# A change to a kernel

A Trainium2 kernel in raw Bass. Each change is traced through the code before it is run; then its result is given, and at the end why.

## The inputs

From the reference program:

~~~python
kernel_name = 'mk_conv_seq_d1_conv_nhwc96_r2_b53883'
~~~

The reference program's inputs, by name, type and shape:

~~~text
x: float32 [4, 128, 128, 48]
L0_conv_norm1_g: float32 [48]
L0_conv_norm1_b: float32 [48]
L0_conv_qkv_w: float32 [48, 144]
L0_conv_qkv_b: float32 [144]
L0_conv_proj_w: float32 [48, 48]
L0_conv_proj_b: float32 [48]
L0_conv_rel_bias_table: float32 [225, 3]
L0_conv_norm2_g: float32 [48]
L0_conv_norm2_b: float32 [48]
L0_conv_fc1_w: float32 [48, 192]
L0_conv_fc1_b: float32 [192]
L0_conv_fc2_w: float32 [192, 48]
L0_conv_fc2_b: float32 [48]
~~~

## The kernel

This version passes the check below. Parts that the changes do not touch are left out, as marked.

~~~python
from contextlib import ExitStack
import numpy as np
import concourse.bass as bass
from concourse import mybir
from concourse.alu_op_type import AluOpType as ALU
F32 = mybir.dt.float32
F32R = mybir.dt.float32r
ACT = mybir.ActivationFunctionType
AX = mybir.AxisListType
IMAGES, H, W, C = 4, 128, 128, 48
WIN = 8
TOK = WIN * WIN
HEADS = 3
HD = C // HEADS
HID = 4 * C
SCALE = HD ** -0.5
EPS = 1e-5
STRIPES = IMAGES * H // WIN
BATCHES = STRIPES // 2
QUADS = 8
HALF = 4
C2 = 2 * C
ROW = 2 * WIN * C
REL = 2 * WIN - 1
TABLE = REL * REL
CHUNKS = 2 * HID // 128
MIX = 2 * 2 * HD + 2
GROUPS = 2 * WIN
def swin_block(nc, x, n1g, n1b, qkvw, qkvb, projw, projb, table, n2g, n2b, w1, b1, w2, b2, out):
    with ExitStack() as ctx:
        def sb(name, shape, dtype=F32):
            return ctx.enter_context(nc.sbuf_tensor(name, shape, dtype))
        def ps(name):
            return ctx.enter_context(nc.psum_tensor(name, [128, 512], F32))
        def sem(name):
            return ctx.enter_context(nc.semaphore(name))
# ... lines 37 to 40 left out
        x_in = sb("x_in", [128, ROW])
        stats = sb("stats", [128, GROUPS, 6])
# ... lines 43 to 45 left out
        fourth = sb("fourth", [128, GROUPS])
        centred = sb("centred", [128, GROUPS, C])
        normed = sb("normed", [128, WIN, C2])
        tokens_t = sb("tokens_t", [C2 + 1, QUADS, 2 * TOK])
        q_blocks = sb("q_blocks", [C2, 2, 2, TOK])
        k_blocks = sb("k_blocks", [C2, 2, HEADS, TOK])
        v_blocks = sb("v_blocks", [128, 2, HEADS, MIX])
        neg_max = sb("neg_max", [128, 2 * HEADS], F32R)
        probs = sb("probs", [128, HEADS, 2, TOK])
        probs_t = sb("probs_t", [128, HEADS, 128])
        inv_sum = sb("inv_sum", [128, HEADS, 2])
        heads = sb("heads", [128, 2, HEADS, HD])
        heads_t = sb("heads_t", [C2 + 1, WIN, QUADS * 2 * WIN])
        tokens2_t = sb("tokens2_t", [C2 + 1, 2, HALF * 128])
        hidden = sb("hidden", [128, 2, CHUNKS, HALF * 128])
        wqkv = sb("wqkv", [C2 + 1, 3 * C2])
        wqkv_in = sb("wqkv_in", [C2, 3 * C2])
        wproj = sb("wproj", [C2 + 1, C2])
        wfc1 = sb("wfc1", [C2 + 1, 2 * HID])
        wfc1_in = sb("wfc1_in", [C2, 2 * HID])
        wfc2 = sb("wfc2", [128, CHUNKS, C2])
        fc2_bias = sb("fc2_bias", [128, C])
        gains = sb("gains", [C2, 2])
        shifts = sb("shifts", [C2, 2, C2 + 1])
        bias_row = sb("bias_row", [C2 + 1, 3 * C2 + 2 * HID])
# ... lines 71 to 79 left out
        turn_ps = ps("turn_ps")
        q_ps = ps("q_ps")
        kv_ps = ps("kv_ps")
        scores_ps = [ps("scores_ps0"), ps("scores_ps1")]
        probs_t_ps = ps("probs_t_ps")
        mixed_ps = ps("mixed_ps")
        heads_t_ps = ps("heads_t_ps")
        fc1_ps = [q_ps, kv_ps, probs_t_ps]
        fc2_ps = scores_ps
        zeroed = sem("zeroed")
        weights_in = sem("weights_in")
        weights_ok = sem("weights_ok")
        consts_made = sem("consts_made")
        pool_step = sem("pool_step")
        setup_dve = sem("setup_dve")
        blocks_zeroed = sem("blocks_zeroed")
        bias_mm = sem("bias_mm")
        x_loaded = sem("x_loaded")
        res_loaded = sem("res_loaded")
        stats_ok = sem("stats_ok")
        normed_ok = sem("normed_ok")
        small_step = sem("small_step")
        turned = sem("turned")
        tokens_t_ok = sem("tokens_t_ok")
        q_mm = sem("q_mm")
        kv_mm = sem("kv_mm")
        q_ok = sem("q_ok")
# ... lines 107 to 111 left out
        probs_ok = sem("probs_ok")
        probs_turned = sem("probs_turned")
        probs_t_ok = sem("probs_t_ok")
        mixed_mm = sem("mixed_mm")
        inv_ok = sem("inv_ok")
        heads_ok = sem("heads_ok")
        heads_turned = sem("heads_turned")
        heads_t_ok = sem("heads_t_ok")
        proj_mm = sem("proj_mm")
        x2_ok = sem("x2_ok")
        stats2_ok = sem("stats2_ok")
        normed2_ok = sem("normed2_ok")
        biased2_ok = sem("biased2_ok")
        small2_step = sem("small2_step")
        turned2 = sem("turned2")
        tokens2_t_ok = sem("tokens2_t_ok")
        fc1_mm = sem("fc1_mm")
        hidden_ok = sem("hidden_ok")
        fc2_mm = sem("fc2_mm")
        out_ok = sem("out_ok")
        stored = sem("stored")
        N_WEIGHT_DMAS = 81
        SMALL_STEPS = 10
        def wait(eng, semaphore, count):
            if not (isinstance(count, int) and count <= 0):
                eng.wait_ge(semaphore, count)
        def batches(eng, body):
            body(0, True, False)
            with eng.Fori(1, BATCHES - 1) as n:
                body(n, False, False)
            body(BATCHES - 1, False, True)
        def x2_batch(n):
            return x2[:, bass.ds(n * ROW, ROW)].rearrange("p (a j c) -> p a j c", a=2, j=WIN)
        def x2_half(n, half):
            return x2_batch(n)[:, :, HALF * half:HALF * half + HALF, :].rearrange("p a j c -> p j a c")
        def broadcast(ap, axis, count):
            shape = list(ap.shape)
            shape.insert(axis, count)
            return ap.unsqueeze(axis).to_broadcast(shape)
        block = ctx.enter_context(nc.Block())
        @block.sync
        def _(sp):
            def load_front(n):
                for k in range(QUADS):
                    sp.dma_start(x_in[2 * WIN * k:2 * WIN * k + 2 * WIN, :],
                                 x_front[2 * n + k // HALF, k % HALF]).then_inc(x_loaded, 16)
# ... lines 158 to 160 left out
            def load(dst, src):
                nonlocal count
                sp.dma_start(dst, src).then_inc(weights_in, 16)
                count += 1
            def row(v):
                return v.rearrange("(o n) -> o n", o=1)
            def column(v):
                return v.rearrange("(n o) -> n o", o=1)
# ... lines 169 to 200 left out
            def body(n, first, last):
                if not last:
                    wait(sp, normed_ok, n + 1)
                    load_front(n + 1)
                wait(sp, x2_ok, 2 * n)
                for s in range(2):
                    for a in range(2):
                        sp.dma_start(x2[64 * s:64 * s + 64, bass.ds(n * ROW + a * (ROW // 2), ROW // 2)],
                                     x_back[2 * n + s, a]).then_inc(res_loaded, 16)
# ... lines 210 to 290 left out
                norm_back(n)
        @block.tensor
        def _(pe):
            pe.wait_ge(weights_in, 16 * (N_WEIGHT_DMAS))
            pe.matmul(q_ps[0:C2 + 1, 0:3 * C2], shifts[:, 0, :], wqkv_in[:, :], start=True, stop=True)
            pe.matmul(kv_ps[0:C2 + 1, 0:2 * HID], shifts[:, 1, :], wfc1_in[:, :], start=True, stop=True).then_inc(bias_mm, 1)
            pe.wait_ge(weights_ok, 1)
            def turn_tokens(half, bank):
                for m in range(HALF):
                    mm = pe.transpose(bank[0:C2, 128 * m:128 * m + 128], normed[:, HALF * half + m, :], ident[:, :])
                mm.then_inc(turned, 1)
            def project_qkv(k):
                tokens = tokens_t[:, k, :]
                pe.matmul(q_ps[0:C2, 0:2 * TOK], wqkv[:, 0:C2], tokens, start=True, stop=True).then_inc(q_mm, 1)
                pe.matmul(kv_ps[0:C2, 0:2 * TOK], wqkv[:, C2:2 * C2], tokens, start=True, stop=True)
                pe.matmul(kv_ps[:, 128:128 + C2], tokens, wqkv[:, 2 * C2:3 * C2], start=True, stop=True).then_inc(kv_mm, 1)
            def scores(k):
                bank = scores_ps[k % 2]
                pe.matmul(bank[:, 0:2 * HEADS * TOK], flip_r[:, :], pos[:, :, :].rearrange("p a n -> p (a n)"),
                          start=True, stop=False, skip_group_check=True)
                for a in range(2):
                    at = HEADS * TOK * a
                    mm = pe.matmul(bank[:, at:at + HEADS * TOK], q_blocks[:, a, :, :].rearrange("p b q -> p (b q)"),
                                   k_blocks[:, a, :, :].rearrange("p h t -> p (h t)"),
                                   start=False, stop=False, skip_group_check=True)
                mm.then_inc(scores_mm, 1)
            def less_max(k):
                pe.matmul(scores_ps[k % 2][:, 0:2 * HEADS * TOK].rearrange("p (r t) -> p r t", t=TOK), ident_r[:, :],
                          broadcast(neg_max[:, :], 2, TOK),
                          start=False, stop=True, skip_group_check=True).then_inc(less_max_mm, 1)
            def turn_probs():
                for h in range(HEADS):
                    mm = pe.transpose(probs_t_ps[:, 128 * h:128 * h + 128],
                                      probs[:, h, :, :].rearrange("p a t -> p (a t)"), ident[:, :])
                mm.then_inc(probs_turned, 1)
            def mix(k):
                for h in range(HEADS):
                    mm = pe.matmul(mixed_ps[:, MIX * h:MIX * h + MIX], probs_t[:, h, :], v_blocks[:, k % 2, h, :],
                                   start=True, stop=True)
                mm.then_inc(mixed_mm, 1)
            def turn_heads():
                pe.transpose(heads_t_ps[0:C2, 0:128], heads[:, :, :, :].rearrange("p a h d -> p (a h d)"),
                             ident[:, :]).then_inc(heads_turned, 1)
            def project_heads(half):
                for m in range(HALF):
                    mm = pe.matmul(turn_ps[:, C2 * m:C2 * m + C2], heads_t[:, HALF * half + m, :], wproj[:, :],
                                   start=True, stop=True)
                mm.then_inc(proj_mm, 1)
            def body(n, first, last):
                g0 = QUADS * n
                for k in range(QUADS):
                    if k == 2 and not first:
                        wait(pe, heads_t_ok, g0)
                        project_heads(0)
                    wait(pe, q_ok, g0 + k + 1)
                    wait(pe, k_ok, g0 + k + 1)
                    wait(pe, probs_ok, g0 + k - 1)
                    scores(k)
                    if k == 2 and not first:
                        wait(pe, x2_ok, 2 * n - 1)
                        project_heads(1)
                    if not (first and k < 2):
                        wait(pe, heads_ok, g0 + k - 1)
                        wait(pe, heads_t_ok, g0 + k - 2)
                        if k == 7 and not last:
                            wait(pe, tokens_t_ok, 2 * n + 4)
                        turn_heads()
                    if not (last and k == QUADS - 1):
                        if k == QUADS - 1:
                            wait(pe, tokens_t_ok, 2 * n + 4)
                        wait(pe, v_ok, g0 + k + 1)
                        project_qkv((k + 1) % QUADS)
                    wait(pe, max_ok, g0 + k + 1)
                    less_max(k)
                    if not (first and k == 0):
                        wait(pe, probs_t_ok, g0 + k)
                        wait(pe, heads_ok, g0 + k - 1)
                        mix((k - 1) % 2)
                    wait(pe, probs_ok, g0 + k + 1)
                    turn_probs()
                    if k == 6 and not last:
                        wait(pe, normed_ok, n + 2)
                        wait(pe, x2_ok, 2 * n)
                        turn_tokens(0, turn_ps)
                        wait(pe, heads_t_ok, g0 + k - 1)
                        turn_tokens(1, heads_t_ps)
            pe.wait_ge(consts_made, 1)
            pe.wait_ge(normed_ok, 1)
            turn_tokens(0, turn_ps)
            turn_tokens(1, heads_t_ps)
            pe.wait_ge(tokens_t_ok, 2)
            project_qkv(0)
            batches(pe, body)
            total = QUADS * BATCHES
            pe.wait_ge(heads_ok, total - 1)
            pe.wait_ge(heads_t_ok, total - 2)
            turn_heads()
            pe.wait_ge(probs_t_ok, total)
            mix(1)
            pe.wait_ge(heads_ok, total)
            pe.wait_ge(heads_t_ok, total - 1)
            turn_heads()
            pe.wait_ge(heads_t_ok, total)
            project_heads(0)
            pe.wait_ge(x2_ok, 2 * BATCHES - 1)
            project_heads(1)
            def turn_tokens2(half):
                for m in range(HALF):
                    mm = pe.transpose(turn_ps[0:C2, 128 * m:128 * m + 128], normed[:, HALF * half + m, :], ident[:, :])
                mm.then_inc(turned2, 1)
            def fc1(r, half):
                for chunk in range(CHUNKS):
                    wait(pe, hidden_ok, CHUNKS * (r - 1) + chunk + 1)
                    pe.matmul(fc1_ps[chunk][:, :], wfc1[:, 128 * chunk:128 * chunk + 128], tokens2_t[:, half, :],
                              start=True, stop=True).then_inc(fc1_mm, 1)
            def fc2(half):
                for m in range(HALF):
                    for chunk in range(CHUNKS):
                        mm = pe.matmul(fc2_ps[half][:, C2 * m:C2 * m + C2],
                                       hidden[:, half, chunk, 128 * m:128 * m + 128], wfc2[:, chunk, :],
                                       start=(chunk == 0), stop=(chunk == CHUNKS - 1))
                mm.then_inc(fc2_mm, 1)
            def back(n, first, last):
                for half in range(2):
                    r = 2 * n + half
                    wait(pe, tokens2_t_ok, r + 1)
                    fc1(r, half)
                    if not (last and half == 1):
                        if half == 1:
                            wait(pe, normed2_ok, n + 2)
                        turn_tokens2(1 - half)
                    if not (first and half == 0):
                        wait(pe, hidden_ok, CHUNKS * r)
                        wait(pe, out_ok, r - 2)
                        fc2(1 - half)
# ... lines 426 to 432 left out
        @block.scalar
        def _(act):
            def tokens_out(bank, half):
                act.activation(
                    tokens_t[0:C2, :, :].rearrange("c k (ai j) -> c j (k ai)", j=WIN)[:, HALF * half:HALF * half + HALF, :],
                    bank[0:C2, :].rearrange("c (j t) -> c j t", j=HALF), ACT.Copy).then_inc(tokens_t_ok, 1)
            def k_out():
                for h in range(HEADS):
                    rows = slice(2 * HD * h, 2 * HD * h + 2 * HD)
                    ins = act.activation(k_blocks[rows, :, h, :],
                                         kv_ps[rows, 0:2 * TOK].rearrange("p (a t) -> p a t", a=2), ACT.Copy)
                ins.then_inc(k_ok, 1)
            def v_out(k):
                for a in range(2):
                    rows = slice(TOK * a, TOK * a + TOK)
                    dst = v_blocks[rows, k % 2, :, 0:MIX - 2].rearrange("p h (b a d) -> p b h a d", b=2, a=2)
                    ins = act.activation(dst[:, :, :, a, :],
                                         kv_ps[rows, 128:128 + C2].rearrange("p (b h d) -> p b h d", b=2, h=HEADS), ACT.Copy)
                ins.then_inc(v_ok, 1)
            def exp(k):
                act.activation(probs[:, :, :, :].rearrange("p h a t -> p a h t"),
                               scores_ps[k % 2][:, 0:2 * HEADS * TOK].rearrange("p (a h t) -> p a h t", a=2, h=HEADS),
                               ACT.Exp).then_inc(probs_ok, 1)
            def heads_out(k):
                act.activation(heads_t[0:C2, :, 2 * WIN * k:2 * WIN * k + 2 * WIN],
                               heads_t_ps[0:C2, 0:128].rearrange("c (bi j) -> c j bi", j=WIN), ACT.Copy
                               ).then_inc(heads_t_ok, 1)
            def body(n, first, last):
                g0 = QUADS * n
                for k in range(QUADS):
                    if k == QUADS - 1 and not last:
                        wait(act, turned, 2 * n + 3)
                        wait(act, kv_mm, g0 + QUADS)
                        tokens_out(turn_ps, 0)
                        wait(act, turned, 2 * n + 4)
                        tokens_out(heads_t_ps, 1)
                    if not (first and k < 2):
                        wait(act, heads_turned, g0 + k - 1)
                        heads_out((k - 2) % QUADS)
                    if not (last and k == QUADS - 1):
                        wait(act, kv_mm, g0 + k + 2)
                        k_out()
                    wait(act, less_max_mm, g0 + k + 1)
                    exp(k)
                    if not (last and k == QUADS - 1):
                        wait(act, mixed_mm, g0 + k)
                        v_out(k + 1)
            act.wait_ge(consts_made, 1)
            act.wait_ge(turned, 1)
            tokens_out(turn_ps, 0)
            act.wait_ge(turned, 2)
            tokens_out(heads_t_ps, 1)
            act.wait_ge(blocks_zeroed, 1)
            act.wait_ge(kv_mm, 1)
            k_out()
            v_out(0)
            batches(act, body)
            total = QUADS * BATCHES
            for g in range(total - 2, total):
                act.wait_ge(heads_turned, g + 1)
                heads_out(g % QUADS)
            with act.Fori(0, BATCHES) as n:
                for half in range(2):
                    for chunk in range(CHUNKS):
                        act.wait_ge(fc1_mm, CHUNKS * (2 * n + half) + chunk + 1)
                        act.activation(hidden[:, half, chunk, :], fc1_ps[chunk][:, :], ACT.Gelu).then_inc(hidden_ok, 1)
        @block.vector
        def _(dve):
            dve.memset(tokens_t[C2:C2 + 1, :, :], 1.0)
            dve.memset(tokens2_t[C2:C2 + 1, :, :], 1.0)
            dve.memset(heads_t[C2:C2 + 1, :, :], 1.0)
            dve.memset(k_blocks[:, :, :, :], 0.0)
            dve.memset(v_blocks[:, :, :, :], 0.0).then_inc(setup_dve, 1)
            dve.wait_ge(setup_dve, 1)
            for a in range(2):
# ... lines 508 to 517 left out
            dve.tensor_copy(pos_high[:, :], pos_flat).then_inc(setup_dve, 1)
            dve.wait_ge(bias_mm, 1)
            dve.tensor_tensor(wqkv[C2:C2 + 1, :], q_ps[C2:C2 + 1, 0:3 * C2], bias_row[C2:C2 + 1, 0:3 * C2], ALU.add)
            dve.tensor_tensor(wfc1[C2:C2 + 1, :], kv_ps[C2:C2 + 1, 0:2 * HID],
                              bias_row[C2:C2 + 1, 3 * C2:3 * C2 + 2 * HID], ALU.add)
            dve.wait_ge(setup_dve, 2)
            for a in range(2):
                dve.tensor_copy(pos[0:TOK, a, :], pos_high[0:TOK, :].bitcast(F32))
                ins = dve.tensor_tensor(pos[TOK:2 * TOK, a, :], pos_flat[TOK:2 * TOK, :],
                                        pos_high[TOK:2 * TOK, :].bitcast(F32), ALU.subtract)
            ins.then_inc(weights_ok, 1)
            def take_stats(source, groups):
                for group in groups:
                    ins = dve.bn_stats(stats[:, group, :], source[:, group, :])
                return ins
            x_groups = x_in[:, :].rearrange("p (g c) -> p g c", c=C)
            def q_out():
                dve.tensor_tensor(
                    q_blocks[:, :, :, :],
                    broadcast(q_ps[0:C2, 0:2 * TOK].rearrange("p (a q) -> p a q", a=2), 2, 2),
                    broadcast(broadcast(q_mask[:, :], 1, 2), 3, TOK), ALU.mult).then_inc(q_ok, 1)
            def row_max(k):
                dve.tensor_reduce(neg_max[:, :], scores_ps[k % 2][:, 0:2 * HEADS * TOK].rearrange("p (r t) -> p r t", t=TOK),
                                  AX.X, ALU.max, negate=True).then_inc(max_ok, 1)
            def probs_t_out():
                dve.tensor_copy(probs_t[:, :, :], probs_t_ps[:, 0:HEADS * 128].rearrange("p (h q) -> p h q", h=HEADS)
                                ).then_inc(probs_t_ok, 1)
            def normalise(g):
                mixed = mixed_ps[:, 0:HEADS * MIX].rearrange("p (h m) -> p h m", h=HEADS)
                dve.reciprocal(inv_sum[:, :, :], mixed[:, :, MIX - 2:MIX]).then_inc(inv_ok, 1)
                dve.wait_ge(inv_ok, g + 1)
                for b in range(2):
                    rows = slice(TOK * b, TOK * b + TOK)
                    own = mixed[rows, :, 2 * HD * b:2 * HD * b + 2 * HD].rearrange("p h (a d) -> p h a d", a=2)
                    ins = dve.tensor_tensor(heads[rows, :, :, :].rearrange("p a h d -> p h a d"), own,
                                            broadcast(inv_sum[rows, :, :], 3, HD), ALU.mult)
                ins.then_inc(heads_ok, 1)
            def add_proj(n, half):
                tokens = x2_half(n, half)
                dve.tensor_tensor(tokens, turn_ps[:, 0:HALF * C2].rearrange("p (j a c) -> p j a c", j=HALF, a=2),
                                  tokens, ALU.add).then_inc(x2_ok, 1)
            def body(n, first, last):
                g0 = QUADS * n
                for k in range(QUADS):
                    if k == 2 and not first:
                        dve.wait_ge(res_loaded, 64 * n)
                        dve.wait_ge(proj_mm, 2 * n - 1)
                        add_proj(n - 1, 0)
                    wait(dve, scores_mm, g0 + k + 1)
                    row_max(k)
                    if not (last and k == QUADS - 1):
                        wait(dve, q_mm, g0 + k + 2)
                        q_out()
                    if k == 2 and not first:
                        dve.wait_ge(proj_mm, 2 * n)
                        add_proj(n - 1, 1)
                    if not (first and k == 0):
                        wait(dve, mixed_mm, g0 + k)
                        normalise(g0 + k - 1)
                    wait(dve, probs_turned, g0 + k + 1)
                    probs_t_out()
                    if not last:
                        if k == 0:
                            dve.wait_ge(normed_ok, n + 1)
                            dve.wait_ge(x_loaded, 16 * QUADS * (n + 2))
                        if k < 4:
                            ins = take_stats(x_groups, range(4 * k, 4 * k + 4))
                            if k == 3:
                                ins.then_inc(stats_ok, 1)
            dve.wait_ge(x_loaded, 16 * QUADS)
            take_stats(x_groups, range(GROUPS)).then_inc(stats_ok, 1)
            dve.wait_ge(q_mm, 1)
            q_out()
            batches(dve, body)
            total = QUADS * BATCHES
            dve.wait_ge(mixed_mm, total)
            normalise(total - 1)
            dve.wait_ge(res_loaded, 64 * BATCHES)
            for half in range(2):
                dve.wait_ge(proj_mm, 2 * BATCHES - 1 + half)
                add_proj(BATCHES - 1, half)
            def tokens2_out(half):
                dve.tensor_copy(tokens2_t[0:C2, half, :], turn_ps[0:C2, :]).then_inc(tokens2_t_ok, 1)
            def add_mlp(n, half):
                tokens = x2_half(n, half)
                dve.tensor_tensor(tokens, fc2_ps[half][:, 0:HALF * C2].rearrange("p (j a c) -> p j a c", j=HALF, a=2),
                                  tokens, ALU.add).then_inc(out_ok, 1)
            def stats_back(n, part):
                return take_stats(x2_batch(n).rearrange("p a j c -> p (a j) c"), range(8 * part, 8 * part + 8))
            def back(n, first, last):
                for half in range(2):
                    r = 2 * n + half
                    if not last:
                        if half == 0:
                            dve.wait_ge(normed2_ok, n + 1)
                        ins = stats_back(n + 1, half)
                        if half == 1:
                            ins.then_inc(stats2_ok, 1)
                    if not (last and half == 1):
                        dve.wait_ge(turned2, r + 2)
                        tokens2_out(1 - half)
                    if not (first and half == 0):
                        if half == 1:
                            dve.wait_ge(biased2_ok, n + 1)
                        dve.wait_ge(fc2_mm, r)
                        add_mlp(n if half else n - 1, 1 - half)
            dve.wait_ge(x2_ok, 2 * BATCHES)
            stats_back(0, 0)
            stats_back(0, 1).then_inc(stats2_ok, 1)
            dve.wait_ge(turned2, 1)
            tokens2_out(0)
            batches(dve, back)
            dve.wait_ge(fc2_mm, 2 * BATCHES)
            add_mlp(BATCHES - 1, 1)
_P = "L0_conv_"
_INS = ["x"] + [_P + n for n in ("norm1_g", "norm1_b", "qkv_w", "qkv_b", "proj_w", "proj_b", "rel_bias_table",
                                 "norm2_g", "norm2_b", "fc1_w", "fc1_b", "fc2_w", "fc2_b")]
def kernel(**inputs):
# ... lines 636 to 639 left out
    for name in _INS:
# ... lines 641 to 645 left out
        args.append(nc.dram_tensor(f"in_{name}", a.shape, mybir.dt.from_np(a.dtype), kind="ExternalInput").ap())
    args.append(nc.dram_tensor("out", (IMAGES, H, W, C), F32, kind="ExternalOutput").ap())
# ... lines 648 to 651 left out
~~~

## The check

Each version is built for the chip and then run in the instruction-level simulator with its race detector on. The run must end, and the outputs must be finite and agree with the reference within bounds. A version can fail by a data race, a semaphore race, a deadlock, NaN or inf, wrong values, a read of memory that it has not written, or a refusal by the build. The simulator fills memory that was never written with NaN and refuses most reads of bytes that still belong to an earlier tile.

## Change 1, to the kernel above

~~~diff
--- before.py
+++ after.py
@@ -25,6 +25,9 @@
 TABLE = REL * REL
 CHUNKS = 2 * HID // 128
 MIX = 2 * 2 * HD + 2
+V_BUFS = 4
+HIGH, LOW = 0, 1
+PARTS = ((HIGH, LOW), (LOW, HIGH), (HIGH, HIGH))
 GROUPS = 2 * WIN
 def swin_block(nc, x, n1g, n1b, qkvw, qkvb, projw, projb, table, n2g, n2b, w1, b1, w2, b2, out):
     with ExitStack() as ctx:
@@ -46,24 +49,28 @@
         fourth = sb("fourth", [128, GROUPS])
         centred = sb("centred", [128, GROUPS, C])
         normed = sb("normed", [128, WIN, C2])
-        tokens_t = sb("tokens_t", [C2 + 1, QUADS, 2 * TOK])
+        tokens_t = sb("tokens_t", [C2 + 1, 2, QUADS, 2 * TOK], F32R)
         q_blocks = sb("q_blocks", [C2, 2, 2, TOK])
         k_blocks = sb("k_blocks", [C2, 2, HEADS, TOK])
-        v_blocks = sb("v_blocks", [128, 2, HEADS, MIX])
+        v_blocks = sb("v_blocks", [128, V_BUFS, HEADS, MIX])
         neg_max = sb("neg_max", [128, 2 * HEADS], F32R)
         probs = sb("probs", [128, HEADS, 2, TOK])
         probs_t = sb("probs_t", [128, HEADS, 128])
         inv_sum = sb("inv_sum", [128, HEADS, 2])
-        heads = sb("heads", [128, 2, HEADS, HD])
+        heads = sb("heads", [128, 2, 2, HEADS, HD])
         heads_t = sb("heads_t", [C2 + 1, WIN, QUADS * 2 * WIN])
-        tokens2_t = sb("tokens2_t", [C2 + 1, 2, HALF * 128])
-        hidden = sb("hidden", [128, 2, CHUNKS, HALF * 128])
+        tokens2_t = sb("tokens2_t", [C2 + 1, 2, 2, HALF * 128], F32R)
+        hidden_whole = sb("hidden_whole", [128, CHUNKS, HALF * 128])
+        hidden = sb("hidden", [128, 2, 2, CHUNKS, HALF * 128], F32R)
         wqkv = sb("wqkv", [C2 + 1, 3 * C2])
+        wqkv_r = sb("wqkv_r", [C2 + 1, 2, 3 * C2], F32R)
         wqkv_in = sb("wqkv_in", [C2, 3 * C2])
         wproj = sb("wproj", [C2 + 1, C2])
         wfc1 = sb("wfc1", [C2 + 1, 2 * HID])
         wfc1_in = sb("wfc1_in", [C2, 2 * HID])
+        wfc1_r = sb("wfc1_r", [C2 + 1, 2, 2 * HID], F32R)
         wfc2 = sb("wfc2", [128, CHUNKS, C2])
+        wfc2_r = sb("wfc2_r", [128, 2, CHUNKS, C2], F32R)
         fc2_bias = sb("fc2_bias", [128, C])
         gains = sb("gains", [C2, 2])
         shifts = sb("shifts", [C2, 2, C2 + 1])
@@ -100,6 +107,7 @@
         normed_ok = sem("normed_ok")
         small_step = sem("small_step")
         turned = sem("turned")
+        tokens_high = sem("tokens_high")
         tokens_t_ok = sem("tokens_t_ok")
         q_mm = sem("q_mm")
         kv_mm = sem("kv_mm")
@@ -124,8 +132,10 @@
         biased2_ok = sem("biased2_ok")
         small2_step = sem("small2_step")
         turned2 = sem("turned2")
+        tokens2_high = sem("tokens2_high")
         tokens2_t_ok = sem("tokens2_t_ok")
         fc1_mm = sem("fc1_mm")
+        hidden_high = sem("hidden_high")
         hidden_ok = sem("hidden_ok")
         fc2_mm = sem("fc2_mm")
         out_ok = sem("out_ok")
@@ -148,6 +158,9 @@
             shape = list(ap.shape)
             shape.insert(axis, count)
             return ap.unsqueeze(axis).to_broadcast(shape)
+        def token_view(part, half):
+            view = tokens_t[0:C2, part, :, :].rearrange("c k (ai j) -> c j (k ai)", j=WIN)
+            return view[:, HALF * half:HALF * half + HALF, :]
         block = ctx.enter_context(nc.Block())
         @block.sync
         def _(sp):
@@ -291,19 +304,22 @@
                 norm_back(n)
         @block.tensor
         def _(pe):
-            pe.wait_ge(weights_in, 16 * (N_WEIGHT_DMAS))
-            pe.matmul(q_ps[0:C2 + 1, 0:3 * C2], shifts[:, 0, :], wqkv_in[:, :], start=True, stop=True)
-            pe.matmul(kv_ps[0:C2 + 1, 0:2 * HID], shifts[:, 1, :], wfc1_in[:, :], start=True, stop=True).then_inc(bias_mm, 1)
-            pe.wait_ge(weights_ok, 1)
             def turn_tokens(half, bank):
                 for m in range(HALF):
                     mm = pe.transpose(bank[0:C2, 128 * m:128 * m + 128], normed[:, HALF * half + m, :], ident[:, :])
                 mm.then_inc(turned, 1)
+            def product(out, left, right):
+                for i, (p, q) in enumerate(PARTS):
+                    mm = pe.matmul(out, left(p), right(q), start=(i == 0), stop=(i == len(PARTS) - 1))
+                return mm
             def project_qkv(k):
-                tokens = tokens_t[:, k, :]
-                pe.matmul(q_ps[0:C2, 0:2 * TOK], wqkv[:, 0:C2], tokens, start=True, stop=True).then_inc(q_mm, 1)
-                pe.matmul(kv_ps[0:C2, 0:2 * TOK], wqkv[:, C2:2 * C2], tokens, start=True, stop=True)
-                pe.matmul(kv_ps[:, 128:128 + C2], tokens, wqkv[:, 2 * C2:3 * C2], start=True, stop=True).then_inc(kv_mm, 1)
+                def tokens(part):
+                    return tokens_t[:, part, k, :]
+                def weights(m):
+                    return lambda part: wqkv_r[:, part, C2 * m:C2 * m + C2]
+                product(kv_ps[0:C2, 0:2 * TOK], weights(1), tokens)
+                product(kv_ps[:, 128:128 + C2], tokens, weights(2)).then_inc(kv_mm, 1)
+                product(q_ps[0:C2, 0:2 * TOK], weights(0), tokens).then_inc(q_mm, 1)
             def scores(k):
                 bank = scores_ps[k % 2]
                 pe.matmul(bank[:, 0:2 * HEADS * TOK], flip_r[:, :], pos[:, :, :].rearrange("p a n -> p (a n)"),
@@ -325,17 +341,21 @@
                 mm.then_inc(probs_turned, 1)
             def mix(k):
                 for h in range(HEADS):
-                    mm = pe.matmul(mixed_ps[:, MIX * h:MIX * h + MIX], probs_t[:, h, :], v_blocks[:, k % 2, h, :],
+                    mm = pe.matmul(mixed_ps[:, MIX * h:MIX * h + MIX], probs_t[:, h, :], v_blocks[:, k % V_BUFS, h, :],
                                    start=True, stop=True)
                 mm.then_inc(mixed_mm, 1)
-            def turn_heads():
-                pe.transpose(heads_t_ps[0:C2, 0:128], heads[:, :, :, :].rearrange("p a h d -> p (a h d)"),
+            def turn_heads(k):
+                pe.transpose(heads_t_ps[0:C2, 0:128], heads[:, k % 2, :, :, :].rearrange("p a h d -> p (a h d)"),
                              ident[:, :]).then_inc(heads_turned, 1)
             def project_heads(half):
                 for m in range(HALF):
                     mm = pe.matmul(turn_ps[:, C2 * m:C2 * m + C2], heads_t[:, HALF * half + m, :], wproj[:, :],
                                    start=True, stop=True)
                 mm.then_inc(proj_mm, 1)
+            def turn_heads_of(g, k):
+                wait(pe, heads_ok, g + 1)
+                wait(pe, heads_t_ok, g)
+                turn_heads(k)
             def body(n, first, last):
                 g0 = QUADS * n
                 for k in range(QUADS):
@@ -346,50 +366,52 @@
                     wait(pe, k_ok, g0 + k + 1)
                     wait(pe, probs_ok, g0 + k - 1)
                     scores(k)
+                    if k == 6 and not last:
+                        wait(pe, normed_ok, n + 2)
+                        wait(pe, x2_ok, 2 * n)
+                        turn_tokens(0, turn_ps)
+                        wait(pe, heads_t_ok, g0 + k - 2)
+                        turn_tokens(1, heads_t_ps)
+                    if k == 7 and not last:
+                        wait(pe, tokens_t_ok, 2 * n + 4)
+                        turn_heads_of(g0 + k - 3, k - 3)
+                    if not (first and k == 0):
+                        wait(pe, probs_ok, g0 + k)
+                        wait(pe, probs_t_ok, g0 + k - 1)
+                        turn_probs()
                     if k == 2 and not first:
                         wait(pe, x2_ok, 2 * n - 1)
                         project_heads(1)
-                    if not (first and k < 2):
-                        wait(pe, heads_ok, g0 + k - 1)
-                        wait(pe, heads_t_ok, g0 + k - 2)
-                        if k == 7 and not last:
-                            wait(pe, tokens_t_ok, 2 * n + 4)
-                        turn_heads()
                     if not (last and k == QUADS - 1):
-                        if k == QUADS - 1:
-                            wait(pe, tokens_t_ok, 2 * n + 4)
                         wait(pe, v_ok, g0 + k + 1)
                         project_qkv((k + 1) % QUADS)
                     wait(pe, max_ok, g0 + k + 1)
                     less_max(k)
+                    if not (first and k < 2) and not (k == 6 and not last):
+                        turn_heads_of(g0 + k - 2, k - 2)
                     if not (first and k == 0):
                         wait(pe, probs_t_ok, g0 + k)
                         wait(pe, heads_ok, g0 + k - 1)
-                        mix((k - 1) % 2)
-                    wait(pe, probs_ok, g0 + k + 1)
-                    turn_probs()
-                    if k == 6 and not last:
-                        wait(pe, normed_ok, n + 2)
-                        wait(pe, x2_ok, 2 * n)
-                        turn_tokens(0, turn_ps)
-                        wait(pe, heads_t_ok, g0 + k - 1)
-                        turn_tokens(1, heads_t_ps)
+                        mix(k - 1)
             pe.wait_ge(consts_made, 1)
             pe.wait_ge(normed_ok, 1)
             turn_tokens(0, turn_ps)
             turn_tokens(1, heads_t_ps)
+            pe.wait_ge(weights_in, 16 * (N_WEIGHT_DMAS))
+            pe.matmul(q_ps[0:C2 + 1, 0:3 * C2], shifts[:, 0, :], wqkv_in[:, :], start=True, stop=True)
+            pe.matmul(kv_ps[0:C2 + 1, 0:2 * HID], shifts[:, 1, :], wfc1_in[:, :], start=True, stop=True).then_inc(bias_mm, 1)
+            pe.wait_ge(weights_ok, 1)
             pe.wait_ge(tokens_t_ok, 2)
             project_qkv(0)
             batches(pe, body)
             total = QUADS * BATCHES
-            pe.wait_ge(heads_ok, total - 1)
-            pe.wait_ge(heads_t_ok, total - 2)
-            turn_heads()
+            pe.wait_ge(probs_ok, total)
+            pe.wait_ge(probs_t_ok, total - 1)
+            turn_probs()
+            turn_heads_of(total - 2, QUADS - 2)
             pe.wait_ge(probs_t_ok, total)
-            mix(1)
-            pe.wait_ge(heads_ok, total)
-            pe.wait_ge(heads_t_ok, total - 1)
-            turn_heads()
+            mix(QUADS - 1)
+            turn_heads_of(total - 1, QUADS - 1)
             pe.wait_ge(heads_t_ok, total)
             project_heads(0)
             pe.wait_ge(x2_ok, 2 * BATCHES - 1)
@@ -400,15 +422,17 @@
                 mm.then_inc(turned2, 1)
             def fc1(r, half):
                 for chunk in range(CHUNKS):
-                    wait(pe, hidden_ok, CHUNKS * (r - 1) + chunk + 1)
-                    pe.matmul(fc1_ps[chunk][:, :], wfc1[:, 128 * chunk:128 * chunk + 128], tokens2_t[:, half, :],
-                              start=True, stop=True).then_inc(fc1_mm, 1)
+                    wait(pe, hidden_high, CHUNKS * (r - 1) + chunk + 1)
+                    product(fc1_ps[chunk][:, :], lambda part: wfc1_r[:, part, 128 * chunk:128 * chunk + 128],
+                            lambda part: tokens2_t[:, half, part, :]).then_inc(fc1_mm, 1)
             def fc2(half):
                 for m in range(HALF):
+                    out_m = fc2_ps[half][:, C2 * m:C2 * m + C2]
                     for chunk in range(CHUNKS):
-                        mm = pe.matmul(fc2_ps[half][:, C2 * m:C2 * m + C2],
-                                       hidden[:, half, chunk, 128 * m:128 * m + 128], wfc2[:, chunk, :],
-                                       start=(chunk == 0), stop=(chunk == CHUNKS - 1))
+                        for i, (p, q) in enumerate(PARTS):
+                            mm = pe.matmul(out_m, hidden[:, half, p, chunk, 128 * m:128 * m + 128],
+                                           wfc2_r[:, q, chunk, :], start=(chunk == i == 0),
+                                           stop=(chunk == CHUNKS - 1 and i == len(PARTS) - 1))
                 mm.then_inc(fc2_mm, 1)
             def back(n, first, last):
                 for half in range(2):
@@ -433,9 +457,11 @@
         @block.scalar
         def _(act):
             def tokens_out(bank, half):
-                act.activation(
-                    tokens_t[0:C2, :, :].rearrange("c k (ai j) -> c j (k ai)", j=WIN)[:, HALF * half:HALF * half + HALF, :],
-                    bank[0:C2, :].rearrange("c (j t) -> c j t", j=HALF), ACT.Copy).then_inc(tokens_t_ok, 1)
+                act.activation(token_view(HIGH, half), bank[0:C2, :].rearrange("c (j t) -> c j t", j=HALF),
+                               ACT.Copy).then_inc(tokens_high, 1)
+            def probs_t_out():
+                act.activation(probs_t[:, :, :], probs_t_ps[:, 0:HEADS * 128].rearrange("p (h q) -> p h q", h=HEADS),
+                               ACT.Copy).then_inc(probs_t_ok, 1)
             def k_out():
                 for h in range(HEADS):
                     rows = slice(2 * HD * h, 2 * HD * h + 2 * HD)
@@ -445,7 +471,7 @@
             def v_out(k):
                 for a in range(2):
                     rows = slice(TOK * a, TOK * a + TOK)
-                    dst = v_blocks[rows, k % 2, :, 0:MIX - 2].rearrange("p h (b a d) -> p b h a d", b=2, a=2)
+                    dst = v_blocks[rows, k % V_BUFS, :, 0:MIX - 2].rearrange("p h (b a d) -> p b h a d", b=2, a=2)
                     ins = act.activation(dst[:, :, :, a, :],
                                          kv_ps[rows, 128:128 + C2].rearrange("p (b h d) -> p b h d", b=2, h=HEADS), ACT.Copy)
                 ins.then_inc(v_ok, 1)
@@ -457,49 +483,76 @@
                 act.activation(heads_t[0:C2, :, 2 * WIN * k:2 * WIN * k + 2 * WIN],
                                heads_t_ps[0:C2, 0:128].rearrange("c (bi j) -> c j bi", j=WIN), ACT.Copy
                                ).then_inc(heads_t_ok, 1)
+            def heads_of(g, k):
+                wait(act, heads_turned, g + 1)
+                heads_out(k % QUADS)
             def body(n, first, last):
                 g0 = QUADS * n
                 for k in range(QUADS):
-                    if k == QUADS - 1 and not last:
-                        wait(act, turned, 2 * n + 3)
-                        wait(act, kv_mm, g0 + QUADS)
-                        tokens_out(turn_ps, 0)
-                        wait(act, turned, 2 * n + 4)
-                        tokens_out(heads_t_ps, 1)
-                    if not (first and k < 2):
-                        wait(act, heads_turned, g0 + k - 1)
-                        heads_out((k - 2) % QUADS)
+                    if k == 7 and not last:
+                        heads_of(g0 + k - 3, k - 3)
+                    if not (first and k == 0):
+                        wait(act, probs_turned, g0 + k)
+                        probs_t_out()
                     if not (last and k == QUADS - 1):
                         wait(act, kv_mm, g0 + k + 2)
                         k_out()
                     wait(act, less_max_mm, g0 + k + 1)
                     exp(k)
                     if not (last and k == QUADS - 1):
-                        wait(act, mixed_mm, g0 + k)
                         v_out(k + 1)
-            act.wait_ge(consts_made, 1)
+                    if not (first and k < 2) and not (k == 6 and not last):
+                        heads_of(g0 + k - 2, k - 2)
+                    if k == 6 and not last:
+                        wait(act, turned, 2 * n + 4)
+                        wait(act, q_mm, g0 + QUADS)
+                        tokens_out(turn_ps, 0)
+                        tokens_out(heads_t_ps, 1)
+            act.wait_ge(blocks_zeroed, 1)
             act.wait_ge(turned, 1)
             tokens_out(turn_ps, 0)
             act.wait_ge(turned, 2)
             tokens_out(heads_t_ps, 1)
-            act.wait_ge(blocks_zeroed, 1)
             act.wait_ge(kv_mm, 1)
             k_out()
             v_out(0)
             batches(act, body)
             total = QUADS * BATCHES
-            for g in range(total - 2, total):
-                act.wait_ge(heads_turned, g + 1)
-                heads_out(g % QUADS)
-            with act.Fori(0, BATCHES) as n:
+            act.wait_ge(probs_turned, total)
+            probs_t_out()
+            heads_of(total - 2, QUADS - 2)
+            heads_of(total - 1, QUADS - 1)
+            def tokens2_out(half):
+                act.activation(tokens2_t[0:C2, half, HIGH, :], turn_ps[0:C2, :], ACT.Copy).then_inc(tokens2_high, 1)
+            def back(n, first, last):
                 for half in range(2):
+                    r = 2 * n + half
                     for chunk in range(CHUNKS):
-                        act.wait_ge(fc1_mm, CHUNKS * (2 * n + half) + chunk + 1)
-                        act.activation(hidden[:, half, chunk, :], fc1_ps[chunk][:, :], ACT.Gelu).then_inc(hidden_ok, 1)
+                        wait(act, fc1_mm, CHUNKS * r + chunk + 1)
+                        wait(act, hidden_ok, CHUNKS * (r - 1) + chunk + 1)
+                        act.activation(hidden_whole[:, chunk, :], fc1_ps[chunk][:, :], ACT.Gelu)
+                        act.activation(hidden[:, half, HIGH, chunk, :], fc1_ps[chunk][:, :], ACT.Gelu
+                                       ).then_inc(hidden_high, 1)
+                    if not (last and half == 1):
+                        wait(act, turned2, r + 2)
+                        tokens2_out(1 - half)
+            act.wait_ge(turned2, 1)
+            tokens2_out(0)
+            batches(act, back)
         @block.vector
         def _(dve):
-            dve.memset(tokens_t[C2:C2 + 1, :, :], 1.0)
-            dve.memset(tokens2_t[C2:C2 + 1, :, :], 1.0)
+            def take_stats(source, groups):
+                for group in groups:
+                    ins = dve.bn_stats(stats[:, group, :], source[:, group, :])
+                return ins
+            x_groups = x_in[:, :].rearrange("p (g c) -> p g c", c=C)
+            def stats_back(n, part):
+                return take_stats(x2_batch(n).rearrange("p a j c -> p (a j) c"), range(8 * part, 8 * part + 8))
+            dve.wait_ge(x_loaded, 16 * QUADS)
+            take_stats(x_groups, range(GROUPS)).then_inc(stats_ok, 1)
+            for part, value in ((HIGH, 1.0), (LOW, 0.0)):
+                dve.memset(tokens_t[C2:C2 + 1, part, :, :].bitcast(F32), value)
+                dve.memset(tokens2_t[C2:C2 + 1, :, part, :].bitcast(F32), value)
             dve.memset(heads_t[C2:C2 + 1, :, :], 1.0)
             dve.memset(k_blocks[:, :, :, :], 0.0)
             dve.memset(v_blocks[:, :, :, :], 0.0).then_inc(setup_dve, 1)
@@ -519,18 +572,20 @@
             dve.wait_ge(bias_mm, 1)
             dve.tensor_tensor(wqkv[C2:C2 + 1, :], q_ps[C2:C2 + 1, 0:3 * C2], bias_row[C2:C2 + 1, 0:3 * C2], ALU.add)
             dve.tensor_tensor(wfc1[C2:C2 + 1, :], kv_ps[C2:C2 + 1, 0:2 * HID],
-                              bias_row[C2:C2 + 1, 3 * C2:3 * C2 + 2 * HID], ALU.add)
-            dve.wait_ge(setup_dve, 2)
+                              bias_row[C2:C2 + 1, 3 * C2:3 * C2 + 2 * HID], ALU.add).then_inc(setup_dve, 1)
+            dve.wait_ge(setup_dve, 3)
             for a in range(2):
                 dve.tensor_copy(pos[0:TOK, a, :], pos_high[0:TOK, :].bitcast(F32))
                 ins = dve.tensor_tensor(pos[TOK:2 * TOK, a, :], pos_flat[TOK:2 * TOK, :],
                                         pos_high[TOK:2 * TOK, :].bitcast(F32), ALU.subtract)
+            split = ((wqkv_r, wqkv[:, :], 1), (wfc1_r, wfc1[:, :], 1), (wfc2_r, wfc2[:, :, :], 1))
+            for parts, whole, _ in split:
+                ins = dve.tensor_copy(parts[:, HIGH], whole)
+            ins.then_inc(setup_dve, 1)
+            dve.wait_ge(setup_dve, 4)
+            for parts, whole, _ in split:
+                ins = dve.tensor_tensor(parts[:, LOW], whole, parts[:, HIGH].bitcast(F32), ALU.subtract)
             ins.then_inc(weights_ok, 1)
-            def take_stats(source, groups):
-                for group in groups:
-                    ins = dve.bn_stats(stats[:, group, :], source[:, group, :])
-                return ins
-            x_groups = x_in[:, :].rearrange("p (g c) -> p g c", c=C)
             def q_out():
                 dve.tensor_tensor(
                     q_blocks[:, :, :, :],
@@ -539,17 +594,17 @@
             def row_max(k):
                 dve.tensor_reduce(neg_max[:, :], scores_ps[k % 2][:, 0:2 * HEADS * TOK].rearrange("p (r t) -> p r t", t=TOK),
                                   AX.X, ALU.max, negate=True).then_inc(max_ok, 1)
-            def probs_t_out():
-                dve.tensor_copy(probs_t[:, :, :], probs_t_ps[:, 0:HEADS * 128].rearrange("p (h q) -> p h q", h=HEADS)
-                                ).then_inc(probs_t_ok, 1)
-            def normalise(g):
+            def tokens_rest(bank, half):
+                dve.tensor_tensor(token_view(LOW, half), bank[0:C2, :].rearrange("c (j t) -> c j t", j=HALF),
+                                  token_view(HIGH, half).bitcast(F32), ALU.subtract).then_inc(tokens_t_ok, 1)
+            def normalise(g, k):
                 mixed = mixed_ps[:, 0:HEADS * MIX].rearrange("p (h m) -> p h m", h=HEADS)
                 dve.reciprocal(inv_sum[:, :, :], mixed[:, :, MIX - 2:MIX]).then_inc(inv_ok, 1)
                 dve.wait_ge(inv_ok, g + 1)
                 for b in range(2):
                     rows = slice(TOK * b, TOK * b + TOK)
                     own = mixed[rows, :, 2 * HD * b:2 * HD * b + 2 * HD].rearrange("p h (a d) -> p h a d", a=2)
-                    ins = dve.tensor_tensor(heads[rows, :, :, :].rearrange("p a h d -> p h a d"), own,
+                    ins = dve.tensor_tensor(heads[rows, k % 2, :, :, :].rearrange("p a h d -> p h a d"), own,
                                             broadcast(inv_sum[rows, :, :], 3, HD), ALU.mult)
                 ins.then_inc(heads_ok, 1)
             def add_proj(n, half):
@@ -573,9 +628,16 @@
                         add_proj(n - 1, 1)
                     if not (first and k == 0):
                         wait(dve, mixed_mm, g0 + k)
-                        normalise(g0 + k - 1)
-                    wait(dve, probs_turned, g0 + k + 1)
-                    probs_t_out()
+                        normalise(g0 + k - 1, k - 1)
+                    if k == 6 and not last:
+                        for half, bank in enumerate((turn_ps, heads_t_ps)):
+                            wait(dve, tokens_high, 2 * n + 3 + half)
+                            tokens_rest(bank, half)
+                    if last and k == 0:
+                        dve.wait_ge(normed_ok, BATCHES)
+                        dve.wait_ge(x2_ok, 2)
+                        stats_back(0, 0)
+                        stats_back(0, 1).then_inc(stats2_ok, 1)
                     if not last:
                         if k == 0:
                             dve.wait_ge(normed_ok, n + 1)
@@ -584,48 +646,48 @@
                             ins = take_stats(x_groups, range(4 * k, 4 * k + 4))
                             if k == 3:
                                 ins.then_inc(stats_ok, 1)
-            dve.wait_ge(x_loaded, 16 * QUADS)
-            take_stats(x_groups, range(GROUPS)).then_inc(stats_ok, 1)
+            for half, bank in enumerate((turn_ps, heads_t_ps)):
+                dve.wait_ge(tokens_high, half + 1)
+                tokens_rest(bank, half)
             dve.wait_ge(q_mm, 1)
             q_out()
             batches(dve, body)
             total = QUADS * BATCHES
             dve.wait_ge(mixed_mm, total)
-            normalise(total - 1)
+            normalise(total - 1, QUADS - 1)
             dve.wait_ge(res_loaded, 64 * BATCHES)
             for half in range(2):
                 dve.wait_ge(proj_mm, 2 * BATCHES - 1 + half)
                 add_proj(BATCHES - 1, half)
-            def tokens2_out(half):
-                dve.tensor_copy(tokens2_t[0:C2, half, :], turn_ps[0:C2, :]).then_inc(tokens2_t_ok, 1)
+            def tokens2_rest(half):
+                dve.tensor_tensor(tokens2_t[0:C2, half, LOW, :], turn_ps[0:C2, :],
+                                  tokens2_t[0:C2, half, HIGH, :].bitcast(F32), ALU.subtract).then_inc(tokens2_t_ok, 1)
             def add_mlp(n, half):
                 tokens = x2_half(n, half)
                 dve.tensor_tensor(tokens, fc2_ps[half][:, 0:HALF * C2].rearrange("p (j a c) -> p j a c", j=HALF, a=2),
                                   tokens, ALU.add).then_inc(out_ok, 1)
-            def stats_back(n, part):
-                return take_stats(x2_batch(n).rearrange("p a j c -> p (a j) c"), range(8 * part, 8 * part + 8))
             def back(n, first, last):
                 for half in range(2):
                     r = 2 * n + half
-                    if not last:
-                        if half == 0:
-                            dve.wait_ge(normed2_ok, n + 1)
-                        ins = stats_back(n + 1, half)
-                        if half == 1:
-                            ins.then_inc(stats2_ok, 1)
                     if not (last and half == 1):
-                        dve.wait_ge(turned2, r + 2)
-                        tokens2_out(1 - half)
+                        wait(dve, tokens2_high, r + 2)
+                        tokens2_rest(1 - half)
+                    for chunk in range(CHUNKS):
+                        wait(dve, hidden_high, CHUNKS * r + chunk + 1)
+                        dve.tensor_tensor(hidden[:, half, LOW, chunk, :], hidden_whole[:, chunk, :],
+                                          hidden[:, half, HIGH, chunk, :].bitcast(F32), ALU.subtract
+                                          ).then_inc(hidden_ok, 1)
                     if not (first and half == 0):
                         if half == 1:
-                            dve.wait_ge(biased2_ok, n + 1)
-                        dve.wait_ge(fc2_mm, r)
+                            wait(dve, biased2_ok, n + 1)
+                        wait(dve, fc2_mm, r)
                         add_mlp(n if half else n - 1, 1 - half)
-            dve.wait_ge(x2_ok, 2 * BATCHES)
-            stats_back(0, 0)
-            stats_back(0, 1).then_inc(stats2_ok, 1)
-            dve.wait_ge(turned2, 1)
-            tokens2_out(0)
+                    if half == 0 and not last:
+                        wait(dve, small2_step, SMALL_STEPS * n + 3)
+                        stats_back(n + 1, 0)
+                        stats_back(n + 1, 1).then_inc(stats2_ok, 1)
+            dve.wait_ge(tokens2_high, 1)
+            tokens2_rest(0)
             batches(dve, back)
             dve.wait_ge(fc2_mm, 2 * BATCHES)
             add_mlp(BATCHES - 1, 1)
~~~

### Trace

1. Hunks in order.
- Constants `V_BUFS`, `PARTS`.
- `tokens_t`, `tokens2_t` and `hidden` become F32R high/low pairs. `hidden_whole`, `wqkv_r`, `wfc1_r` and `wfc2_r` are new, `v_blocks` has 4 slots, `heads` has 2.
- Semaphores `tokens_high`, `tokens2_high`, `hidden_high`; helper `token_view`.
- Tensor engine: bias matmuls move after the first `turn_tokens`; `product` issues three matmuls; q is projected last; `turn_probs` lags one step; `turn_heads` and `turn_tokens` move.
- Scalar: writes high parts, takes over `probs_t_out`, loses the `mixed_mm` wait, and gains `back`.
- Vector: first statistics moved to the front, weight splits, low parts, `stats_back(0)` in the last batch, later ones behind `small2_step`.

2. Space. x2 as used is 32*768*4 = 98304 bytes per partition. With `hidden` 24576, `hidden_whole` 6144, both token tiles 8192 each and the rest, the visible tiles come to about 187 KB (decimal). The unseen constants appear to be a few KB, against about 213 KB usable. No refusal is indicated.

3. Operand legality. Both operands of each `product` are F32R; the weights are rounded by `tensor_copy` and `tensor_tensor` writing F32R tiles. Shapes are 97x96 by 97x128, 97x128 by 97x96, and 97x128 by 97x512; one fp32 output of 512 fills one bank. The ones row is memset via `.bitcast(F32)` with 1.0 and 0.0, exact in any rounding. Vector subtraction has one PSUM input and one SBUF input, all from partition 0.

4. Values. `PARTS` gives H*L + L*H + H*H. On row 96, tokens are (1, 0), so the bias sum is w_L + w_H. `start=(chunk == i == 0)` is true only for chunk 0, i 0, so each fc2 column range is one group. In `kv_ps` the v group's start clears bits of a finished k group; the Trainium skill's PSUM page says bits are cleared, not data.

5. Setup order. Vector first waits `x_loaded` 128, then gives `stats_ok`. PE turns tokens after `normed_ok` 1, then issues the bias matmuls, so Vector's `bias_mm` wait is met without Scalar. `setup_dve` is 1 at `v_blocks`, 2 at `pos_high`, 3 at wfc1's bias row, 4 after the high copies; the waits for 3 and 4 match. All 81 weight loads precede `bias_mm`, which covers `wfc2`. The scaling of wqkv rows is left out, but PE used those weights after `weights_ok`, from this same Vector stream. Scalar lost `consts_made`, and `turned` 1 carries it, PE having waited first.

6. Does a middle batch overwrite `tokens_t` early? The project at step k raises `q_mm` to g0+k+2, so step 6 gives g0+8, after tokens 7 are read. Scalar waits exactly `q_mm, g0 + QUADS`. Vector waits `tokens_high` 2n+3 and 2n+4 before reading each bank, and PE waits `tokens_t_ok, 2 * n + 4` at step 7 before touching `heads_t_ps` or projecting. Initial counts are 2 and 2, so n=0 asks for 3 and 4. Closed, bank conflict included.

7. Heads schedule. Step 5 turns head g0+3; step 6 turns none; step 7 turns g0+4 early and g0+5 late; the next steps 0 and 1 turn g0+6 and g0+7. Scalar mirrors this. `turn_tokens(1, heads_t_ps)` at step 6 waits `heads_t_ok` g0+4, which is head g0+3 evacuated. `heads` slot reuse: normalise(g0+6) follows mix at step 7, after head g0+4 was turned. In the last batch step 6 turns g0+4, step 7 g0+5, and the tail the other two.

8. Probabilities. `exp(k)` overwrites `probs` after `probs_turned` g0+k, so the prior turn has read it. `probs_t` is rewritten after `probs_turned`, which follows the previous mix in PE order; the skill's TensorE page states matmuls complete in program order. `turn_probs` waits `probs_t_ok, g0 + k - 1`, freeing its bank.

9. Is the removed `mixed_mm` wait needed for `v_out(k + 1)`? The slot last held v of k-3, mixed at PE step k-2. Scalar has waited `less_max_mm` g0+k+1, issued later on PE. Slots survive batch edges: -1 mod 4 is 3, equal to 7 mod 4. Nothing is lost.

10. Back phase. At r, Scalar waits `hidden_ok` 3(r-1)+chunk+1 before rewriting `hidden_whole`, and fc1(r) follows fc2(r-2) on PE, so `hidden[half]` is free. The first Gelu has no increment; the second follows it on Scalar's strict FIFO. fc1 waits `hidden_high`, meaning both bank reads are done. fc2 waits `hidden_ok` 3r, covering low and high. `turn_ps` is rewritten after `tokens2_t_ok` r+1, past both readers.

11. Cycles in the back phase? Vector at r wants `tokens2_high` r+2, after Scalar's three chunks of r; those need `fc1_mm` of r and `hidden_ok` of r-1. PE at half 1 wants `normed2_ok` n+2, from `stats2_ok`, given by Vector at the end of half 0 after `fc2_mm` 2n, which PE issues first. For the last trip the conditions drop the next tokens. It moves.

12. Early `stats_back(0)`. Vector waits `normed_ok` 32, so the statistics of the last front are consumed, and `x2_ok` 2. May norm_back(0) then overwrite `normed` too soon? Vector has passed `tokens_high` 64 through `tokens_rest`, hence after the last `turned`; closed.

13. The early `normed2_ok` 1 no longer implies `x2_ok` 64. Would `turn_tokens2(0)` hit `turn_ps` while `add_proj(31, 1)` reads it? The deciding lines 426 to 432 are left out. Seven lines are hidden, where a `normed2_ok` wait, the turn, `batches`, two closing waits and `fc2(1)` make six, so a separate wait has room. This stays open without evidence of a fault.

14. `SMALL_STEPS * n + 3` frees `stats` after three steps of norm_back(n). Which steps read `stats` is left out. Six fields per group read in three steps is plausible; no printed line contradicts it.

15. The forecast is a pass. The riskiest printed access is Scalar's rewrite of `tokens_t` at step 6, closed by `wait(act, q_mm, g0 + QUADS)`. The residual risk is a data race on `turn_ps` or `stats` behind unseen lines.

Verdict before the run: it passes the check (chance of passing: 73 in 100).

### Result

The version passed the check.

## Why change 1 passed

A near version failed with a data race:

~~~text
RaceCondition: Single-core race (core 0)
READ(wqkv) without proper synchronization with prior op WRITE(wqkv) which is DVE instruction #32, but this READ is only synchronized with DVE instructions through #31.
Prior Instruction I-2179 : DVE TensorTensor wait:S[bias_mm]>=1 out=[dt.float32@wqkv_set+27648:[[288, 1], [1, 288]]] in=[dt.float32@q_ps_set+49152:[[512, 1], [1, 288]], dt.float32@bias_row_set+64512:[[672, 1], [1, 288]]] op=AluOpType.add 
Current Instruction I-2186 : DVE TensorCopy out=[dt.float32r@wqkv_r_set:[[576, 97], [1, 288]]] in=[dt.float32@wqkv_set:[[288, 97], [1, 288]]] 
~~~

From that version to this one:

~~~diff
--- before.py
+++ after.py
@@ -573,6 +573,6 @@
             dve.tensor_tensor(wqkv[C2:C2 + 1, :], q_ps[C2:C2 + 1, 0:3 * C2], bias_row[C2:C2 + 1, 0:3 * C2], ALU.add)
             dve.tensor_tensor(wfc1[C2:C2 + 1, :], kv_ps[C2:C2 + 1, 0:2 * HID],
-                              bias_row[C2:C2 + 1, 3 * C2:3 * C2 + 2 * HID], ALU.add)
-            dve.wait_ge(setup_dve, 2)
+                              bias_row[C2:C2 + 1, 3 * C2:3 * C2 + 2 * HID], ALU.add).then_inc(setup_dve, 1)
+            dve.wait_ge(setup_dve, 3)
             for a in range(2):
                 dve.tensor_copy(pos[0:TOK, a, :], pos_high[0:TOK, :].bitcast(F32))
@@ -583,5 +583,5 @@
                 ins = dve.tensor_copy(parts[:, HIGH], whole)
             ins.then_inc(setup_dve, 1)
-            dve.wait_ge(setup_dve, 3)
+            dve.wait_ge(setup_dve, 4)
             for parts, whole, _ in split:
                 ins = dve.tensor_tensor(parts[:, LOW], whole, parts[:, HIGH].bitcast(F32), ALU.subtract)
~~~

The easiest place to break is the new weight split: `dve.tensor_copy(parts[:, HIGH], whole)` reads all 97 partitions of `wqkv`, whose bias row the Vector engine has just written itself.

Before the change, only the tensor engine read that row, after `weights_ok`. Now reader and writer share one queue, and the Trainium skill's VectorE page says the drain between Vector instructions does not make a same-engine read-after-write safe.

The closing lines put `.then_inc(setup_dve, 1)` on the `wfc1` add and `dve.wait_ge(setup_dve, 3)` after it. The `wqkv` add precedes the counted one, so the wait covers both bias rows.

The near version waited only for `setup_dve` 2, the `pos_high` copy. Its message names the pair: I-2179, the bias add, is DVE #32, while the read in I-2186 is ordered only through #31, likely that copy. The `wfc1` copy had the same gap, though the run stopped at `wqkv`.

The second differing wait moves from 3 to 4, because 3 is now reached by the `wfc1` add. Left at 3, it would let the `LOW` subtraction read `HIGH` parts before the copies finish (not run). The deciding rule comes from the skill page and is confirmed by the message.

On a chip. No chip run of this version is shown, and a pass in the simulator leaves that open.

The trace in hindsight. The forecast was right. Step 5 decided it: it counted `setup_dve` as 1, 2, 3 and 4 at the right instructions and matched the waits for 3 and 4. It did not ask whether a Vector read of a row written on the same queue needs that wait, so the reason was only half stated.

One sentence of step 3 is false: not every Vector subtraction has one PSUM and one SBUF input. Those for the weight splits and for `hidden` take two SBUF inputs (`whole` and `parts[:, HIGH]`, `hidden_whole` and the `HIGH` part of `hidden`). All of these start at partition 0, so the verdict is unaffected. 

Steps 13 and 14 rested on left-out lines and on a guess; the pass settles for the simulator that `turn_ps` and `stats` do not race there. Step 2's fit rested partly on unseen tiles, and the build accepted it. No second fault was asserted.

To carry over. When a tile that another engine used to read gains a reader on the engine that writes it, check that a semaphore wait or an explicit drain covers the last write, and recount every later wait on that semaphore.
